# A change to a kernel

A Trainium2 kernel in Tile. Each change is traced through the code before it is run; then its result is given, and at the end why.

## The reference

~~~python
import numpy as np
import jax
import jax.numpy as jnp
def _softmax(x, axis=-1):
    return jax.nn.softmax(x, axis=axis)
def _gelu(x):
    return jax.nn.gelu(x, approximate=True)
def _silu(x):
    return jax.nn.silu(x)
def _sigmoid(x):
    return jax.nn.sigmoid(x)
def _layernorm(x, axis=-1, eps=1e-5):
    m = jnp.mean(x, axis=axis, keepdims=True)
    v = jnp.var(x, axis=axis, keepdims=True)
    return (x - m) / jnp.sqrt(v + eps)
def _scatter_add(tgt, idx, src, axis=0):
    return tgt.at[idx].add(src)
def _segment_sum(src, seg, n):
    return jax.ops.segment_sum(src, seg, n)
kernel_name = 'mk_adj_preln_d1_adj_1024_03d2e8'
def setup_inputs(seed: int = 0):
    np.random.seed(seed)
    _w = jnp.asarray
    def _rec_inputs():
        import jax
        import jax.numpy as jnp
        _gk = jax.random.key(seed)
        x = 7.22e-05 + 1 * jax.random.normal(jax.random.fold_in(_gk, 1), (3327, 1024), jnp.float32)
        _a = jax.random.bernoulli(jax.random.fold_in(_gk, 2), 0.00240457, (3327, 3327))
        _a = jnp.logical_or(_a, jnp.swapaxes(_a, -1, -2))
        _a = jnp.logical_or(_a, jnp.eye(3327, dtype=bool))
        adj = _a.astype(jnp.int32)
        return x, adj
    x, adj = _rec_inputs()
    def _L0_gnn_setup():
        import jax, jax.numpy as jnp
        import numpy as np
        N, D, O = (8192, 1024, 1024)
        key = jax.random.key(seed)
        ks = jax.random.split(key, 6)
        s = 1.0 / np.sqrt(D)
        x = jax.random.normal(ks[0], (N, D), dtype=jnp.float32)
        adj = jax.random.randint(ks[1], (N, N), 0, 2, dtype=jnp.int32)
        Wf = jax.random.normal(ks[2], (D, D), dtype=jnp.float32) * s
        Wg = jax.random.normal(ks[3], (D, D), dtype=jnp.float32) * s
        W = jax.random.normal(ks[4], (D, O), dtype=jnp.float32) * s
        bf = jnp.zeros((D,), dtype=jnp.float32)
        bg = jnp.zeros((D,), dtype=jnp.float32)
        bW = jnp.zeros((O,), dtype=jnp.float32)
        return {'x': x, 'adj': adj, 'Wf': Wf, 'bf': bf, 'Wg': Wg, 'bg': bg, 'W': W, 'bW': bW}
    _L0_gnn_all = _L0_gnn_setup()
    _L0_gnn_in = {k: v for k, v in _L0_gnn_all.items() if k in ('Wf', 'bf', 'Wg', 'bg', 'W', 'bW', )}
    del _L0_gnn_all
    return {
        "x": x,
        "adj": adj,
        "L0_gnn_Wf": _L0_gnn_in["Wf"],
        "L0_gnn_bf": _L0_gnn_in["bf"],
        "L0_gnn_Wg": _L0_gnn_in["Wg"],
        "L0_gnn_bg": _L0_gnn_in["bg"],
        "L0_gnn_W": _L0_gnn_in["W"],
        "L0_gnn_bW": _L0_gnn_in["bW"],
    }
def reference(x, adj, L0_gnn_Wf, L0_gnn_bf, L0_gnn_Wg, L0_gnn_bg, L0_gnn_W, L0_gnn_bW):
    import jax
    import jax.numpy as jnp
    def _L0_gnn_ref(x, adj, Wf, bf, Wg, bg, W, bW):
        import jax, jax.numpy as jnp
        import numpy as np
        N, D, O = (8192, 1024, 1024)
        NEG = jnp.float32(-9000000000000000.0)
        f = x @ Wf + bf
        g = x @ Wg + bg
        e = jax.nn.relu(f @ g.T)
        scores = jnp.where(adj > 0, e, NEG)
        attention = jax.nn.softmax(scores, axis=1)
        x_W = x @ W + bW
        return attention @ x_W
    h = jnp.maximum(_layernorm(x, axis=-1), 0.0)
    x = x + _L0_gnn_ref(h, adj, L0_gnn_Wf, L0_gnn_bf, L0_gnn_Wg, L0_gnn_bg, L0_gnn_W, L0_gnn_bW)
    return x
~~~

## The kernel

This version passes the check below.

~~~python
from contextlib import ExitStack
import concourse.bass as bass
import concourse.tile as tile
from concourse import mybir
from concourse.masks import make_identity, make_lower_triangular, make_upper_triangular
from concourse._compat import with_exitstack
FP = mybir.dt.float32
I32 = mybir.dt.int32
AF = mybir.ActivationFunctionType
ALU = mybir.AluOpType
AX = mybir.AxisListType
PSUM = bass.MemoryType.PSUM
DRAM = bass.MemoryType.DRAM
NEG = -9000000000000000.0
BIG = 3.0e38
EPS = 1e-5
BF = mybir.dt.bfloat16
SEG = 16
KM = 40
KL = 24
MORE = 2
NBIN = 48
CAPS = [37, 25, 23, 22, 21, 21, 20, 20, 19, 19, 18, 18, 17, 17, 17, 16, 16, 15, 15, 15, 14, 14, 13, 13, 12, 11]
ORDER = [24, *range(24), 25]
ONE_CHUNK = 16
AHEAD = 3
LAG = 4
@with_exitstack
def dense_path(
    ctx: ExitStack,
    tc: tile.TileContext,
    x: bass.AP,
    adj: bass.AP,
    Wf: bass.AP,
    bf: bass.AP,
    Wg: bass.AP,
    bg: bass.AP,
    W: bass.AP,
    bW: bass.AP,
    out: bass.AP,
):
    nc = tc.nc
    N, D = x.shape
    O = W.shape[1]
    P = 128
    CB = 512
    KD = D // P
    NT = (N + P - 1) // P
    NB = (N + CB - 1) // CB
    TPB = CB // P
    OH = O // CB
    R = 2
    def rows(t):
        return min(P, N - t * P)
    def cols(b):
        return min(CB, N - b * CB)
    const = ctx.enter_context(tc.tile_pool(name="const", bufs=1))
    big = ctx.enter_context(tc.tile_pool(name="big", bufs=1))
    dram = ctx.enter_context(tc.tile_pool(name="dram", bufs=1, space=DRAM))
    ident = const.tile([P, P], FP, name="ident")
    make_identity(nc, ident)
    eps = const.tile([P, 1], FP, name="eps")
    nc.gpsimd.memset(eps, EPS)
    bf_sb = const.tile([P, KD], FP, name="bf_sb")
    bg_sb = const.tile([P, KD], FP, name="bg_sb")
    T = [big.tile([P, KD, cols(b)], FP, name=f"T{b}") for b in range(NB)]
    xw_d = [dram.tile([rows(t), O], FP, name=f"xw_d{t}") for t in range(NT)]
    fT_d = [dram.tile([P, KD, rows(t)], FP, name=f"fT_d{t}") for t in range(NT)]
    with tc.tile_pool(name="weights", bufs=2) as wpool:
        def load_weight(w, name):
            w_sb = wpool.tile([P, KD, w.shape[1]], FP, tag="w", name=name)
            for k in range(KD):
                nc.gpsimd.dma_start(w_sb[:, k, :], w[k * P : (k + 1) * P, :])
            return w_sb
        with tc.tile_pool(name="ln", bufs=3) as ln, tc.tile_pool(name="lnc", bufs=1) as lnc, tc.tile_pool(
            name="p_tr", bufs=3, space=PSUM
        ) as p_tr, tc.tile_pool(name="p_xw", bufs=4, space=PSUM) as p_xw:
            bW_sb = lnc.tile([P, O], FP, name="bW_sb")
            def normed_T(t):
                n = rows(t)
                xt = ln.tile([P, D], FP, name="xt")
                nc.sync.dma_start(xt[:n], x[t * P : t * P + n, :])
                st = ln.tile([P, D // CB, 6], FP, name="st")
                for c in range(D // CB):
                    nc.vector.bn_stats(st[:n, c, :], xt[:n, c * CB : (c + 1) * CB])
                mv = ln.tile([P, 2], FP, name="mv")
                nc.vector.bn_aggr(mv[:n], st[:n])
                rstd = ln.tile([P, 1], FP, name="rstd")
                nc.scalar.activation(rstd[:n], mv[:n, 1:2], AF.Sqrt, bias=eps[:n])
                nc.vector.reciprocal(rstd[:n], rstd[:n])
                nc.vector.tensor_scalar(
                    xt[:n], xt[:n], mv[:n, 0:1], rstd[:n], op0=ALU.subtract, op1=ALU.mult
                )
                b, c0 = t // TPB, (t % TPB) * P
                for k0 in range(0, KD, 4):
                    ps = p_tr.tile([P, 4, P], FP, name="ps_tr")
                    for k in range(4):
                        nc.tensor.transpose(
                            ps[:, k, :n], xt[:n, (k0 + k) * P : (k0 + k + 1) * P], ident[:n, :n]
                        )
                    nc.scalar.activation(T[b][:, k0 : k0 + 4, c0 : c0 + n], ps[:, :, :n], AF.Relu)
            def xw_rows(t):
                n = rows(t)
                b, c0 = t // TPB, (t % TPB) * P
                xw = ln.tile([P, O], FP, name="xw")
                for o in range(OH):
                    ps = p_xw.tile([P, CB], FP, name="ps_xw")
                    for k in range(KD):
                        nc.tensor.matmul(
                            ps[:n],
                            T[b][:, k, c0 : c0 + n],
                            W_sb[:, k, o * CB : (o + 1) * CB],
                            start=(k == 0),
                            stop=(k == KD - 1),
                        )
                    nc.vector.tensor_add(
                        xw[:n, o * CB : (o + 1) * CB], ps[:n], bW_sb[:n, o * CB : (o + 1) * CB]
                    )
                nc.sync.dma_start(xw_d[t], xw[:n])
            W_sb = load_weight(W, "W_sb")
            nc.gpsimd.dma_start(bW_sb, bass.AP(tensor=bW.tensor, offset=bW.offset, ap=[[0, P], [1, O]]))
            nc.gpsimd.dma_start(bf_sb, bf.rearrange("(k p) -> p k", p=P))
            nc.gpsimd.dma_start(bg_sb, bg.rearrange("(k p) -> p k", p=P))
            Wf_sb = load_weight(Wf, "Wf_sb")
            normed_T(0)
            for t in range(NT):
                if t + 1 < NT:
                    normed_T(t + 1)
                xw_rows(t)
        with tc.tile_pool(name="stage", bufs=2) as stage, tc.tile_pool(
            name="p_fg", bufs=8, space=PSUM
        ) as p_fg:
            def project_T(b, w_sb, bias):
                n = cols(b)
                s = stage.tile([P, KD, CB], FP, name="s")
                for d in range(KD):
                    ps = p_fg.tile([P, CB], FP, name="ps_fg")
                    for k in range(KD):
                        nc.tensor.matmul(
                            ps[:, :n],
                            w_sb[:, k, d * P : (d + 1) * P],
                            T[b][:, k, :],
                            start=(k == 0),
                            stop=(k == KD - 1),
                        )
                    nc.scalar.activation(s[:, d, :n], ps[:, :n], AF.Identity, bias=bias[:, d : d + 1])
                return s
            for b in range(NB):
                s = project_T(b, Wf_sb, bf_sb)
                for t in range(b * TPB, min(NT, (b + 1) * TPB)):
                    c0 = (t % TPB) * P
                    nc.sync.dma_start(fT_d[t], s[:, :, c0 : c0 + rows(t)])
            Wg_sb = load_weight(Wg, "Wg_sb")
            for b in range(NB):
                s = project_T(b, Wg_sb, bg_sb)
                nc.vector.tensor_copy(T[b], s[:, :, : cols(b)])
    fpool = ctx.enter_context(tc.tile_pool(name="fT", bufs=2))
    spool = ctx.enter_context(tc.tile_pool(name="scores", bufs=2))
    ptpool = ctx.enter_context(tc.tile_pool(name="PT", bufs=1))
    apool = ctx.enter_context(tc.tile_pool(name="adj", bufs=3))
    mpool = ctx.enter_context(tc.tile_pool(name="limit", bufs=2))
    xwpool = ctx.enter_context(tc.tile_pool(name="xw", bufs=4))
    opool = ctx.enter_context(tc.tile_pool(name="res", bufs=2))
    small = ctx.enter_context(tc.tile_pool(name="small", bufs=4))
    p_s = ctx.enter_context(tc.tile_pool(name="p_s", bufs=2, space=PSUM))
    p_t = ctx.enter_context(tc.tile_pool(name="p_t", bufs=2, space=PSUM))
    p_o = ctx.enter_context(tc.tile_pool(name="p_o", bufs=1, space=PSUM))
    def attention(t):
        n = rows(t)
        fT = fpool.tile([P, KD, P], FP, name="fT")
        nc.sync.dma_start(fT[:, :, :n], fT_d[t])
        S = spool.tile([P, N], FP, name="S")
        mx = small.tile([P, NB], FP, name="mx")
        for b in range(NB):
            w = cols(b)
            a = apool.tile([P, CB], I32, name="a")
            nc.gpsimd.dma_start(a[:n, :w], adj[t * P : t * P + n, b * CB : b * CB + w])
            lim = mpool.tile([P, CB], FP, name="lim")
            nc.vector.tensor_scalar(lim[:n, :w], a[:n, :w], 0.0, BIG, op0=ALU.is_gt, op1=ALU.mult)
            nc.vector.tensor_scalar(lim[:n, :w], lim[:n, :w], NEG, None, op0=ALU.add)
            ps = p_s.tile([P, CB], FP, name="ps_s")
            for k in range(KD):
                nc.tensor.matmul(
                    ps[:n, :w], fT[:, k, :n], T[b][:, k, :], start=(k == 0), stop=(k == KD - 1)
                )
            sb = S[:n, b * CB : b * CB + w]
            nc.vector.scalar_tensor_tensor(sb, ps[:n, :w], 0.0, lim[:n, :w], op0=ALU.max, op1=ALU.min)
            nc.vector.tensor_reduce(mx[:n, b : b + 1], sb, AX.X, ALU.max)
        nmx = small.tile([P, 1], FP, name="nmx")
        nc.vector.tensor_reduce(nmx[:n], mx[:n], AX.X, ALU.max, negate=True)
        rs = small.tile([P, 1], FP, name="rs")
        nc.scalar.activation(S[:n], S[:n], AF.Exp, bias=nmx[:n], accum_out=rs[:n])
        nc.vector.reciprocal(rs[:n], rs[:n])
        return S, rs
    def transpose(t, S, PT):
        n = rows(t)
        c0 = (t % R) * P
        for g, j0 in enumerate(range(0, NT, 4)):
            js = range(j0, min(NT, j0 + 4))
            ps = p_t.tile([P, 4, P], FP, name="ps_t")
            for j in js:
                nc.tensor.transpose(
                    ps[: rows(j), j - j0, :n], S[:n, j * P : j * P + rows(j)], ident[:n, :n]
                )
            full = sum(rows(j) == P for j in js)
            for m, i0, i1 in ((P, 0, full), (rows(js[-1]), full, len(js))):
                if i1 > i0:
                    to, of = PT[:m, j0 + i0 : j0 + i1, c0 : c0 + n], ps[:m, i0:i1, :n]
                    if g % 2:
                        nc.scalar.copy(to, of)
                    else:
                        nc.vector.tensor_copy(to, of)
    def output(ts, PT, rss):
        acc = {
            (t, o): p_o.tile([P, CB], FP, name=f"acc{t % R}_{o}") for t in ts for o in range(OH)
        }
        for j in range(NT):
            m = rows(j)
            xw = xwpool.tile([P, O], FP, name="xw2")
            nc.sync.dma_start(xw[:m], xw_d[j])
            for t in ts:
                n = rows(t)
                c0 = (t % R) * P
                for o in range(OH):
                    nc.tensor.matmul(
                        acc[t, o][:n],
                        PT[:m, j, c0 : c0 + n],
                        xw[:m, o * CB : (o + 1) * CB],
                        start=(j == 0),
                        stop=(j == NT - 1),
                    )
        for t in ts:
            n = rows(t)
            r = opool.tile([P, O], FP, name="r")
            nc.gpsimd.dma_start(r[:n], x[t * P : t * P + n, :])
            for o in range(OH):
                ro = r[:n, o * CB : (o + 1) * CB]
                nc.vector.scalar_tensor_tensor(
                    ro, acc[t, o][:n], rss[t][:n], ro, op0=ALU.mult, op1=ALU.add
                )
            nc.gpsimd.dma_start(out[t * P : t * P + n, :], r[:n])
    S, rss = {}, {}
    PT = None
    for t in range(NT + 1):
        if t < NT:
            S[t], rss[t] = attention(t)
        if t:
            u = t - 1
            if u % R == 0:
                PT = ptpool.tile([P, NT, R * P], FP, name="PT")
            transpose(u, S[u], PT)
            if u % R == R - 1 or u == NT - 1:
                output(range(u - u % R, u + 1), PT, rss)
@with_exitstack
def edge_path(ctx: ExitStack, tc: tile.TileContext, x, adj, Wf, bf, Wg, bg, W, bW, out, flag):
    nc = tc.nc
    N, D = x.shape
    O = W.shape[1]
    P = 128
    CB = 512
    KD = D // P
    QB = 342
    QW = 3 * QB
    NT = (N + P - 1) // P
    OH = O // CB
    SW = -(-N // SEG)
    PW = KL + 1
    def rows(t):
        return min(P, N - t * P)
    def pieces(t):
        n = rows(t)
        m = n - n % 16
        return [(0, m), (m, n - m)] if 0 < m < n else [(0, n)]
    const = ctx.enter_context(tc.tile_pool(name="const", bufs=1))
    wts = ctx.enter_context(tc.tile_pool(name="wts", bufs=1))
    dram = ctx.enter_context(tc.tile_pool(name="dram", bufs=1, space=DRAM))
    hd = dram.tile([N, D], FP, name="hd")
    pd = dram.tile([N, PW], I32, name="pd")
    cd = dram.tile([N, SEG * 8], FP, name="cd")
    ident = const.tile([P, P], FP, name="ident")
    make_identity(nc, ident)
    iotak = const.tile([P, KM], FP, name="iotak")
    nc.gpsimd.iota(iotak, pattern=[[1, KM]], base=0, channel_multiplier=0, allow_small_or_imprecise_dtypes=True)
    bads = const.tile([P, 3], FP, name="bads")
    nc.gpsimd.memset(bads, 0.0)
    perm = const.tile([P, NT], I32, name="perm")
    final = const.tile([P, 1], I32, name="final")
    A_sb = wts.tile([P, KD, QW], FP, name="A_sb")
    vb = wts.tile([P, QW], FP, name="vb")
    with ExitStack() as part1:
        pool1 = lambda name, bufs, **kw: part1.enter_context(tc.tile_pool(name=name, bufs=bufs, **kw))
        c1 = pool1("c1", 1)
        wrow = pool1("wrow", 2)
        wT = pool1("wT", 2)
        ln = pool1("ln", 6)
        lnj = pool1("lnj", 1)
        kpool = pool1("key", 5)
        cpool = pool1("cand", 2)
        candp = pool1("candp", 4)
        p_tr = pool1("p_tr", 2, space=PSUM)
        p_mm = pool1("p_mm", 4, space=PSUM)
        p_c = pool1("p_c", 1, space=PSUM)
        eps = c1.tile([P, 1], FP, name="eps")
        nc.gpsimd.memset(eps, EPS)
        HW = SEG // 2 * SW
        iotaj = c1.tile([P, HW], FP, name="iotaj")
        nc.gpsimd.iota(iotaj, pattern=[[1, HW]], base=1, channel_multiplier=0, allow_small_or_imprecise_dtypes=True)
        iotap = c1.tile([P, P], FP, name="iotap")
        nc.gpsimd.iota(iotap, pattern=[[1, P]], base=0, channel_multiplier=0, allow_small_or_imprecise_dtypes=True)
        held = p_c.tile([P, NBIN + KL + SEG * 8], FP, name="held")
        iotad, lst, pos = held[:, :NBIN], held[:, NBIN : NBIN + KL], held[:, NBIN + KL :]
        nc.vector.tensor_copy(iotad, iotap[:, :NBIN])
        part = c1.tile([P, 1], FP, name="part_no")
        nc.gpsimd.iota(part, pattern=[[0, 1]], base=0, channel_multiplier=1, allow_small_or_imprecise_dtypes=True)
        tri = c1.tile([P, P], BF, name="tri")
        make_upper_triangular(nc, tri, val=1.0, diag=False)
        low = c1.tile([P, P], BF, name="low")
        make_lower_triangular(nc, low, val=1.0, diag=True)
        onesd = c1.tile([P, NBIN], FP, name="onesd")
        nc.gpsimd.memset(onesd, 1.0)
        pay = c1.tile([P, NT, PW], I32, name="pay")
        deg = pay.bitcast(FP)[:, :, KL]
        half = c1.tile([P, 1], FP, name="half")
        cnt = c1.tile([P, NT], FP, name="cnt")
        rp = c1.tile([P, NT], FP, name="rp")
        oh = c1.tile([P, NT, NBIN], BF, name="oh")
        nc.gpsimd.memset(deg, 1.0)
        nc.gpsimd.memset(cnt, 1.0)
        nc.gpsimd.memset(rp, float(P * 2 * NT))
        nc.gpsimd.memset(oh[:, NT - 1, :], 0.0)
        pre = p_c.tile([P, NBIN], FP, name="pre")
        rs, xs, stats, cands = {}, {}, {}, {}
        def load(t):
            n = rows(t)
            r = rs[t] = kpool.tile([P, N], FP, name="r")
            xt = xs[t] = ln.tile([P, D], FP, name="xt")
            for b, m in pieces(t):
                nc.sync.dma_start(r.bitcast(I32)[b : b + m], adj[t * P + b : t * P + b + m, :])
            for b, m in pieces(t):
                nc.sync.dma_start(xt[b : b + m], x[t * P + b : t * P + b + m, :])
        def degrees(t):
            n, r = rows(t), rs[t]
            a = r.bitcast(I32)
            for i, (b, e) in enumerate([(0, HW), (HW, N)] if t >= NT - 2 else [(0, N)]):
                to = deg[:n, t : t + 1] if not i else half[:n]
                nc.scalar.activation(r[:n, b:e], a[:n, b:e], AF.Sign, accum_out=to)
                if i:
                    nc.scalar.activation(deg[:n, t : t + 1], deg[:n, t : t + 1], AF.Identity, bias=half[:n])
        def keys(t):
            n, r = rows(t), rs[t]
            for b, e in ((0, HW), (HW, N)):
                nc.gpsimd.tensor_mul(r[:n, b:e], r[:n, b:e], iotaj[:n, : e - b])
        def measured(t):
            n, xt = rows(t), xs[t]
            stats[t] = ln.tile([P, 1], FP, name="nmr"), ln.tile([P, 1], FP, name="rstd")
            if t % 2:
                st = lnj.tile([P, D // CB, 6], FP, name="st")
                for c in range(D // CB):
                    nc.vector.bn_stats(st[:n, c, :], xt[:n, c * CB : (c + 1) * CB])
                xs[t, 0] = mv = ln.tile([P, 2], FP, name="mv")
                nc.vector.bn_aggr(mv[:n], st[:n])
        def rooted(t):
            n, xt = rows(t), xs[t]
            nmr, rstd = stats[t]
            if t % 2:
                mv = xs[t, 0]
                nc.scalar.activation(nmr[:n], mv[:n, 0:1], AF.Copy, scale=-1.0)
                nc.scalar.activation(rstd[:n], mv[:n, 1:2], AF.Sqrt, bias=eps[:n])
            else:
                sums = lnj.tile([P, 2], FP, name="sums")
                j = lnj.tile([P, D], BF, name="lnj")
                nc.scalar.activation(j[:n], xt[:n], AF.Copy, accum_out=sums[:n, 0:1])
                nc.scalar.activation(nmr[:n], sums[:n, 0:1], AF.Copy, scale=-1.0 / D)
                j = lnj.tile([P, D], BF, name="lnj")
                nc.scalar.activation(j[:n], xt[:n], AF.Square, bias=nmr[:n], accum_out=sums[:n, 1:2])
                nc.scalar.activation(rstd[:n], sums[:n, 1:2], AF.Sqrt, bias=eps[:n], scale=1.0 / D)
        def inverted(t):
            rstd = stats[t][1]
            nc.vector.reciprocal(rstd[: rows(t)], rstd[: rows(t)])
        def scaled(t):
            n, xt = rows(t), xs[t]
            nmr, rstd = stats[t]
            nc.scalar.activation(nmr[:n], nmr[:n], AF.Copy, scale=rstd[:n])
            nc.scalar.activation(xt[:n], xt[:n], AF.Relu, bias=nmr[:n], scale=rstd[:n])
            for b, m in pieces(t):
                nc.scalar.dma_start(hd[t * P + b : t * P + b + m, :], xt[b : b + m])
        def left(t):
            for b, m in pieces(t):
                nc.scalar.dma_start(cd[t * P + b : t * P + b + m, :], cands[t][b : b + m])
        def edges(t):
            n, r = rows(t), rs[t]
            cand = cands[t] = candp.tile([P, SEG * 8], FP, name="cand")
            for s in range(SEG):
                nc.vector.max(cand[:n, s * 8 : s * 8 + 8], r[:n, s * SW : min(N, (s + 1) * SW)])
            nc.vector.tensor_scalar(
                pos[:n], cand[:n], 0.0, None, op0=ALU.is_gt, op1=ALU.add, accum_out=cnt[:n, t : t + 1]
            )
            upper = slice(SEG // 2 * 8, None)
            nc.vector.scalar_tensor_tensor(
                cand[:n, upper], pos[:n, upper], float(HW), cand[:n, upper], op0=ALU.mult, op1=ALU.add
            )
            for i in range(0, KL, 8):
                nc.vector.max(lst[:n, i : i + 8], cand[:n])
                if i + 8 < KL:
                    nc.vector.match_replace(cand[:n], lst[:n, i : i + 8], cand[:n], 0.0)
            nc.vector.tensor_scalar(pay[:n, t, :KL], lst[:n], 1.0, -1.0, op0=ALU.max, op1=ALU.add)
            nc.vector.tensor_scalar(oh[:n, t, :], iotad[:n], deg[:n, t : t + 1], None, op0=ALU.is_equal)
        def counted(t):
            n = rows(t)
            nc.tensor.matmul(pre, tri, oh[:, t, :], start=(t == 0), stop=False, skip_group_check=True)
            hit = cpool.tile([P, NBIN], FP, name="hit")
            nc.vector.scalar_tensor_tensor(
                hit[:n], pre[:n], 1.0, oh[:n, t, :], op0=ALU.mult, op1=ALU.mult, accum_out=rp[:n, t : t + 1]
            )
            nc.tensor.matmul(pre, low, oh[:, t, :], start=False, stop=(t == NT - 1), skip_group_check=True)
        def store_lists(t0, t1):
            full = min(t1, N // P)
            if full > t0:
                nc.scalar.dma_start(
                    pd[t0 * P : full * P, :].rearrange("(t p) k -> p t k", p=P), pay[:, t0:full, :]
                )
            if t1 > full:
                for b, m in pieces(full):
                    nc.scalar.dma_start(pd[full * P + b : full * P + b + m, :], pay[b : b + m, full, :])
        WgT = c1.tile([P, KD, QW], FP, name="WgT")
        bfT = c1.tile([P, KD], FP, name="bfT")
        bgT = c1.tile([P, KD], FP, name="bgT")
        nc.gpsimd.memset(WgT[:, :, D:], 0.0)
        nc.gpsimd.dma_start(bfT, bf.rearrange("(k p) -> p k", p=P))
        nc.gpsimd.dma_start(bgT, bg.rearrange("(k p) -> p k", p=P))
        nc.gpsimd.tensor_copy(WgT[:, :, D], bgT)
        emptied = []
        def empty(which):
            for e in [e for e in emptied if which(e)]:
                emptied.remove(e)
                e[2]()
        def transposed(t, to, wr):
            for g in range(0, KD, 4):
                ps = p_tr.tile([P, 4, P], FP, name="ps_tr")
                for k in range(4):
                    nc.tensor.transpose(ps[:, k, :], wr[:, (g + k) * P : (g + k + 1) * P], ident)
                emptied.append((t, to, lambda g=g, ps=ps: nc.scalar.copy(to[:, g : g + 4, :], ps)))
        def making_A():
            WfTs = {}
            def load_Wf(t, c):
                WfTs[c] = WfT = wT.tile([P, KD, P], FP, name="WfT")
                if c == KD:
                    nc.scalar.copy(WfT, bfT[:, :, None].to_broadcast([P, KD, P]))
                    return
                wr = wrow.tile([P, D], FP, name="wr")
                nc.sync.dma_start(wr, Wf[c * P : (c + 1) * P, :])
                transposed(t, WfT, wr)
            def product(t, c, o):
                empty(lambda e: e[1] is WfTs[c])
                ps = p_mm.tile([P, CB], FP, name="ps_A")
                for k in range(KD):
                    nc.tensor.matmul(
                        ps[:, :QB], WfTs[c][:, k, :], WgT[:, k, o : o + QB], start=(k == 0), stop=(k == KD - 1)
                    )
                to = A_sb[:, c, o : o + QB] if c < KD else vb[:, o : o + QB]
                emptied.append((t + 1, ps, lambda: nc.scalar.copy(to, ps[:, :QB])))
            load_Wf((yield), 0)
            for c in range(KD + 1):
                product((yield), c, 0)
                product((yield), c, QB)
                if c < KD:
                    load_Wf((yield), c + 1)
                product((yield), c, 2 * QB)
        making, steps = making_A(), 0
        next(making)
        NSTEP, T0, T1 = 4 * (KD + 1), KD // 2, NT - 1
        for i in range(NT + 3):
            empty(lambda e: e[0] < i)
            if i < NT:
                load(i)
                if i < T0:
                    for c in (2 * i, 2 * i + 1):
                        wr = wrow.tile([P, D], FP, name="wr")
                        nc.sync.dma_start(wr, Wg[c * P : (c + 1) * P, :])
                        transposed(i, WgT[:, :, c * P : (c + 1) * P], wr)
                degrees(i)
                keys(i)
                measured(i)
            late = NT - 2
            if i - 3 < late and i >= 3:
                scaled(i - 3)
            if i >= NT:
                for t in range(late, NT) if i == NT else ():
                    inverted(t)
                    scaled(t)
            if i < NT and (i % 2 == 0 or i >= late):
                rooted(i)
            if i and (i - 1) % 2 and i - 1 < late:
                rooted(i - 1)
            if i and i <= NT:
                edges(i - 1)
                if i - 1 < late:
                    inverted(i - 1)
            if i >= 3:
                left(i - 3)
            if i > LAG and i <= NT:
                counted(i - 1 - LAG)
            if i >= 7 and i % 4 == 3:
                store_lists(i - 7, i - 3)
            while T0 <= i < T1 and steps * (T1 - T0) < NSTEP * (i + 1 - T0):
                try:
                    making.send(i)
                except StopIteration:
                    pass
                steps += 1
        for t in range(NT - LAG, NT):
            counted(t)
        store_lists(24, NT)
        caps = c1.tile([P, NT], FP, name="caps")
        for i, cap in enumerate(CAPS):
            nc.gpsimd.memset(caps[:, i : i + 1], float(cap))
        incl = c1.tile([P, NBIN], FP, name="incl")
        nc.vector.tensor_tensor_scan(incl, onesd, pre, 0.0, op0=ALU.mult, op1=ALU.add)
        nc.vector.tensor_scalar(incl, incl, -1.0, float(N), op0=ALU.mult, op1=ALU.add)
        above = kpool.tile([P, N], FP, name="r")[:, : NT * NBIN].rearrange("p (t d) -> p t d", d=NBIN)
        nc.vector.tensor_mul(above, oh, incl[:, None, :].to_broadcast([P, NT, NBIN]))
        rank = c1.tile([P, NT], FP, name="rank")
        nc.vector.tensor_reduce(rank, above, AX.X, ALU.add)
        ranki = c1.tile([P, NT], I32, name="ranki")
        nc.vector.tensor_add(ranki, rank, rp)
        lo = c1.tile([P, NT], I32, name="lo")
        nc.vector.tensor_scalar(lo, ranki, P - 1, None, op0=ALU.bitwise_and)
        hi = c1.tile([P, NT], I32, name="hi")
        nc.vector.tensor_scalar(hi, ranki, 7, None, op0=ALU.logical_shift_right)
        ohp = kpool.tile([P, N], FP, name="r").bitcast(BF)[:, : NT * P].rearrange("p (t d) -> p t d", d=P)
        nc.vector.tensor_tensor(
            ohp, lo[:, :, None].to_broadcast([P, NT, P]), iotap[:, None, :].to_broadcast([P, NT, P]), op=ALU.is_equal
        )
        ohs = c1.tile([P, NT, NT], BF, name="ohs")
        nc.vector.tensor_tensor(
            ohs, hi[:, :, None].to_broadcast([P, NT, NT]), iotap[:, None, :NT].to_broadcast([P, NT, NT]), op=ALU.is_equal
        )
        place = c1.tile([P, NT, 2, NT], BF, name="place")
        nc.vector.tensor_tensor(
            place[:, :, 0, :], ohs, iotap[:, :NT, None].to_broadcast([P, NT, NT]), op=ALU.mult
        )
        nc.vector.tensor_scalar(place[:, :, 1, :], ohs, part, None, op0=ALU.mult)
        ps = p_mm.tile([P, CB], FP, name="ps_A")
        for t in range(NT):
            nc.tensor.matmul(
                ps[:, : 2 * NT], ohp[:, t, :], place[:, t, :, :].rearrange("p a s -> p (a s)"),
                start=(t == 0), stop=(t == NT - 1),
            )
        tens = c1.tile([P, NT], FP, name="tens")
        nc.vector.tensor_copy(tens, ps[:, NT : 2 * NT])
        nc.vector.scalar_tensor_tensor(tens, ps[:, :NT], float(P), tens, op0=ALU.mult, op1=ALU.add)
        nc.vector.tensor_scalar(perm, tens, float(N - 1), None, op0=ALU.min)
        over = c1.tile([P, 1], FP, name="over")
        nc.vector.tensor_scalar(over, part, float(rows(NT - 1)), float(N), op0=ALU.is_ge, op1=ALU.mult)
        nc.vector.tensor_tensor(final, perm[:, NT - 1 : NT], over, op=ALU.add)
        ne = c1.tile([P, NT], FP, name="ne")
        nc.vector.tensor_tensor(ne, deg, cnt, op=ALU.not_equal)
        nc.vector.tensor_reduce(bads[:, 0:1], ne, AX.X, ALU.max)
        nc.vector.tensor_scalar(ne, deg, 1.0, None, op0=ALU.is_lt)
        nc.vector.tensor_reduce(bads[:, 1:2], ne, AX.X, ALU.max)
        slots = c1.tile([P, NT, NT], BF, name="slots")
        nc.vector.tensor_tensor(slots, ohs, caps[:, None, :].to_broadcast([P, NT, NT]), op=ALU.mult)
        has = c1.tile([P, NT], FP, name="has")
        nc.vector.tensor_reduce(has, slots, AX.X, ALU.add)
        nc.vector.scalar_tensor_tensor(ne, has, 1.0, deg, op0=ALU.max, op1=ALU.is_lt)
        nc.vector.tensor_reduce(bads[:, 2:3], ne, AX.X, ALU.max)
    W_sb = ctx.enter_context(tc.tile_pool(name="W", bufs=1)).tile([P, KD, O], FP, name="W_sb")
    nc.sync.dma_start(W_sb, W.rearrange("(k p) o -> p k o", p=P))
    bWb = ctx.enter_context(tc.tile_pool(name="bW", bufs=1)).tile([P, O], FP, name="bWb")
    nc.sync.dma_start(bWb, bW[None, :].to_broadcast([P, O]))
    psp = ctx.enter_context(tc.tile_pool(name="ps", bufs=2))
    gpool = ctx.enter_context(tc.tile_pool(name="G", bufs=25))
    mpool = ctx.enter_context(tc.tile_pool(name="more", bufs=1))
    hpool = ctx.enter_context(tc.tile_pool(name="hp", bufs=1))
    qpool = ctx.enter_context(tc.tile_pool(name="q", bufs=2))
    hTpool = ctx.enter_context(tc.tile_pool(name="hT", bufs=1))
    yTpool = ctx.enter_context(tc.tile_pool(name="yT", bufs=1))
    xpool = ctx.enter_context(tc.tile_pool(name="xp", bufs=2))
    jpool = ctx.enter_context(tc.tile_pool(name="junk", bufs=1))
    small = ctx.enter_context(tc.tile_pool(name="small", bufs=2))
    p_q = ctx.enter_context(tc.tile_pool(name="p_q", bufs=2, space=PSUM))
    p_t = ctx.enter_context(tc.tile_pool(name="p_t", bufs=2, space=PSUM))
    p_y = ctx.enter_context(tc.tile_pool(name="p_y", bufs=1, space=PSUM))
    p_o = ctx.enter_context(tc.tile_pool(name="p_o", bufs=2, space=PSUM))
    def gather(to, table, idx, **kw):
        return nc.gpsimd.indirect_dma_start(
            out=to,
            out_offset=None,
            in_=table,
            in_offset=bass.IndirectOffsetOnAxis(ap=idx, axis=0),
            **kw,
        )
    def transposed2(to, of):
        for g in range(0, KD, 4):
            ps = p_t.tile([P, 4, P], FP, name="ps_t")
            for k in range(4):
                nc.tensor.transpose(ps[:, k, :], of[:, (g + k) * P : (g + k + 1) * P], ident)
            nc.scalar.copy(to[:, g : g + 4, :], ps)
    st = {}
    banks = {}
    def filled(pool, name, row, w, at):
        ps = pool.tile([P, CB], FP, name=name)
        if at < 2:
            nc.tensor.matmul(ps, ident, A_sb[:, 0, :CB], start=True, stop=True)
        o = at * w % row.shape[1]
        nc.scalar.copy(ps[:, :w], row[:, o : o + w])
        banks[name, at] = ps
    for at in range(2):
        filled(p_q, "ps_q", vb, QB, at)
        filled(p_o, "ps_o", bWb, CB, at)
    def prepare(s):
        e = st[s] = {}
        pi = psp.tile([P, PW], I32, name="pi")
        gather(pi, pd[:, :], perm[:, s : s + 1])
        hp = gpool.tile([P, D], FP, name="G") if s == ORDER[1] else hpool.tile([P, D], FP, name="hp")
        gather(hp, hd[:, :], perm[:, s : s + 1])
        hT = hTpool.tile([P, KD, P], FP, name="hT")
        transposed2(hT, hp)
        q = e["q"] = qpool.tile([P, QW], FP, name="q")
        for i, o in enumerate(range(0, QW, QB)):
            at = 3 * ORDER.index(s) + i
            ps = banks.pop(("ps_q", at))
            for k in range(KD):
                nc.tensor.matmul(
                    ps[:, :QB], hT[:, k, :], A_sb[:, k, o : o + QB], start=False, stop=(k == KD - 1),
                    skip_group_check=True,
                )
            nc.scalar.copy(q[:, o : o + QB], ps[:, :QB])
            if at + 2 < 3 * NT:
                filled(p_q, "ps_q", vb, QB, at + 2)
        df = pi.bitcast(FP)[:, KL : KL + 1]
        mask = e["mask"] = small.tile([P, KM], FP, name="mask")
        nc.vector.tensor_scalar(mask, iotak, df, NEG, op0=ALU.is_ge, op1=ALU.mult)
        e["sc"] = small.tile([P, KM], FP, name="sc")
        if s == NT - 1:
            e["x"] = gpool.tile([P, O], FP, name="G")
            gather(e["x"], x[:, :], perm[:, s : s + 1])
        e["edges"] = [pi[:, k : k + 1] for k in range(KL)]
        if s >= MORE:
            return
        ct = xpool.tile([P, O], FP, name="res")[:, : SEG * 8]
        gather(ct, cd[:, :], perm[:, s : s + 1])
        found = mpool.tile([P, KM - KL + 8], FP, name="found")
        for i in range(0, KM - KL + 8, 8):
            nc.vector.max(found[:, i : i + 8], ct)
            if i < KM - KL:
                nc.vector.match_replace(ct, found[:, i : i + 8], ct, 0.0)
        more = mpool.tile([P, KM - KL], I32, name="more")
        nc.vector.tensor_scalar(more, found[:, 8:], 1.0, -1.0, op0=ALU.max, op1=ALU.add)
        e["edges"] += [more[:, k : k + 1] for k in range(KM - KL)]
    G = {}
    def dot(s, k):
        e = st[s]
        g = G[s, k] = gpool.tile([P, D], FP, name="G")
        st["gathered"] = gather(g, hd[:, :], e["edges"][k])
        junk = jpool.tile([P, D], BF, name="junk")
        nc.vector.tensor_tensor_reduce(
            junk, g, e["q"][:, :D], 1.0, e["q"][:, D : D + 1], op0=ALU.mult, op1=ALU.add,
            accum_out=e["sc"][:, k : k + 1],
        )
    def dots_of_first(s, cap):
        e = st[s]
        for k in range(cap):
            G[s, k] = gpool.tile([P, D], FP, name="G")
            st["gathered"] = gather(G[s, k], hd[:, :], e["edges"][k])
        sums = mpool.tile([P, 3, cap], FP, name="sums")
        for i, o in enumerate(range(0, D, QB)):
            w = min(QB, D - o)
            for k in range(cap):
                junk = jpool.tile([P, D], BF, name="junk")
                nc.vector.tensor_tensor_reduce(
                    junk[:, :w], G[s, k][:, o : o + w], e["q"][:, o : o + w], 1.0,
                    e["q"][:, D : D + 1] if o + w == D else 0.0, op0=ALU.mult, op1=ALU.add,
                    accum_out=sums[:, i, k : k + 1],
                )
        nc.vector.tensor_reduce(e["sc"][:, :cap], sums.rearrange("p c k -> p k c"), AX.X, ALU.add)
    def softmax(s, k0, k1, last):
        e = st[s]
        sc = e["sc"][:, k0:k1]
        nc.vector.scalar_tensor_tensor(sc, sc, 0.0, e["mask"][:, k0:k1], op0=ALU.max, op1=ALU.add)
        nm = small.tile([P, 1], FP, name="nm")
        nc.vector.tensor_reduce(nm, sc, AX.X, ALU.max, negate=True)
        if k0:
            nc.vector.tensor_tensor(nm, nm, e["nm"], op=ALU.min)
        l = small.tile([P, 1], FP, name="l")
        nc.scalar.activation(sc, sc, AF.Exp, bias=nm, accum_out=l)
        if k0:
            al = small.tile([P, 1], FP, name="al")
            nc.scalar.activation(al, e["nm"], AF.Exp, bias=nm, scale=-1.0)
            nc.vector.scalar_tensor_tensor(l, e["l"], al, l, op0=ALU.mult, op1=ALU.add)
        if last:
            rs = small.tile([P, 1], FP, name="rs")
            nc.vector.reciprocal(rs, l)
            if k0:
                nc.vector.tensor_tensor(al, al, rs, op=ALU.mult)
            nc.vector.tensor_scalar(sc, sc, rs, None, op0=ALU.mult)
        if k0:
            nc.scalar.activation(e["y"], e["y"], AF.Copy, scale=al)
        e["nm"], e["l"] = nm, l
    def on_tensor(s, k0, k1):
        m = min(max(0, CAPS[s] - 12), k1 - k0 - 2) if s != ORDER[0] else (k1 - k0) // 2
        ks = range(max(k0, 1), k1)
        return [k for i, k in enumerate(ks) if (i + 1) * m // len(ks) > i * m // len(ks)]
    def sum_transposed(e, g, first, last):
        if first:
            e["yT"] = p_y.tile([P, KD, P], FP, name="yT_ps")
        for c in range(KD):
            nc.tensor.matmul(
                e["yT"][:, c, :], g[:, c * P : (c + 1) * P], ident, is_transpose=True,
                start=(first and c % 4 == 0), stop=(last and c % 4 == 3), skip_group_check=True,
            )
    def combine(s, k0, k1, last):
        e = st[s]
        if not k0:
            e["y"] = G[s, 0]
        y = e["y"]
        e["first"] = True
        pe = on_tensor(s, k0, k1) if last else []
        for k in range(k0, k1):
            p = e["sc"][:, k : k + 1]
            g = G[s, k]
            if k in pe:
                nc.scalar.activation(g, g, AF.Copy, scale=p)
                sum_transposed(e, g, e["first"], False)
                e["first"] = False
            elif k == 0:
                nc.scalar.activation(y, y, AF.Copy, scale=p)
            else:
                nc.vector.scalar_tensor_tensor(y, g, p, y, op0=ALU.mult, op1=ALU.add)
    def project(s):
        e = st[s]
        yT = yTpool.tile([P, KD, P], FP, name="yT")
        sum_transposed(e, e["y"], e["first"], True)
        for g in range(0, KD, 4):
            nc.scalar.copy(yT[:, g : g + 4, :], e["yT"][:, g : g + 4, :])
        r = e["r"] = xpool.tile([P, O], FP, name="res")
        for o in range(OH):
            at = OH * ORDER.index(s) + o
            ps = banks.pop(("ps_o", at))
            for k in range(KD):
                nc.tensor.matmul(
                    ps, yT[:, k, :], W_sb[:, k, o * CB : (o + 1) * CB], start=False, stop=(k == KD - 1),
                    skip_group_check=True,
                )
            if s == NT - 1:
                nc.vector.tensor_tensor(
                    r[:, o * CB : (o + 1) * CB], ps, e["x"][:, o * CB : (o + 1) * CB], op=ALU.add
                )
                continue
            nc.scalar.copy(r[:, o * CB : (o + 1) * CB], ps)
            if at + 2 < OH * NT:
                filled(p_o, "ps_o", bWb, CB, at + 2)
        if s < NT - 1:
            gather(r, x[:, :], perm[:, s : s + 1], compute_op=ALU.add)
    def finish(s):
        with tc.issue_after(st["gathered"].ins):
            ins = nc.gpsimd.indirect_dma_start(
                out=out[:, :],
                out_offset=bass.IndirectOffsetOnAxis(ap=perm[:, s : s + 1] if s < N // P else final, axis=0),
                in_=st[s]["r"],
                in_offset=None,
                bounds_check=None if s < N // P else N - 1,
                oob_is_err=s < N // P,
            )
        tc.declare_no_dep(ins.ins, group="results", reason="other rows")
        tc.add_to_no_dep_group("results", ins.ins)
    def failed():
        worst = small.tile([P, 1], FP, name="bad")
        nc.vector.tensor_reduce(worst, bads, AX.X, ALU.max)
        onesf = small.tile([P, 1], FP, name="onesf")
        nc.vector.memset(onesf, 1.0)
        ps = p_t.tile([P, 4, P], FP, name="ps_t")[:, 0, :]
        nc.tensor.matmul(ps[0:1, 0:1], worst, onesf, start=True, stop=True)
        nc.vector.tensor_copy(flag[0:1, 0:1], ps[0:1, 0:1])
        return nc.values_load(flag[0:1, 0:1], min_val=0, max_val=1 << 20)
    units = []
    for s in ORDER:
        cap = CAPS[s]
        half = (cap + 1) // 2
        units += [(s, 0, half), (s, half, cap)] if cap > ONE_CHUNK else [(s, 0, cap)]
    done = set()
    def dots(s, ks):
        for k in ks:
            if (s, k) not in done:
                done.add((s, k))
                dot(s, k)
    prepare(ORDER[0])
    prepare(ORDER[1])
    dots_of_first(ORDER[0], CAPS[ORDER[0]])
    done.update((ORDER[0], k) for k in range(CAPS[ORDER[0]]))
    for i, (s, k0, k1) in enumerate(units):
        last = k1 == CAPS[s]
        at = ORDER.index(s)
        dots(s, range(k0, k1))
        softmax(s, k0, k1, last)
        if i + 1 < len(units):
            s2, a, b = units[i + 1]
            dots(s2, range(a, min(b, a + AHEAD)))
        if last and at:
            finish(ORDER[at - 1])
        combine(s, k0, k1, last)
        if last:
            project(s)
            if at + 2 < NT:
                prepare(ORDER[at + 2])
            if at + 2 == NT - 1:
                bad = failed()
    finish(ORDER[-1])
    return bad
def kernel_body(tc: tile.TileContext, x, adj, Wf, bf, Wg, bg, W, bW, out):
    nc = tc.nc
    with tc.tile_pool(name="flag", bufs=1) as fpool:
        flag = fpool.tile([1, 1], I32, name="flag")
        bad = edge_path(tc, x, adj, Wf, bf, Wg, bg, W, bW, out, flag)
        with tc.If(bad > 0):
            dense_path(tc, x, adj, Wf, bf, Wg, bg, W, bW, out)
_INS = [
    "x", "adj", "L0_gnn_Wf", "L0_gnn_bf", "L0_gnn_Wg", "L0_gnn_bg", "L0_gnn_W", "L0_gnn_bW",
]
def kernel(**inputs):
    import numpy as _np
    import concourse.bacc as _bacc
    import concourse.tile as _tile
    from concourse import mybir as _mybir
    from concourse.bass_utils import run_bass_kernel_spmd as _run
    nc = _bacc.Bacc("TRN2", target_bir_lowering=False, num_devices=1)
    arrays, args = {}, []
    for name in _INS:
        a = _np.ascontiguousarray(inputs[name])
        arrays[f"in_{name}_dram"] = a
        args.append(nc.dram_tensor(f"in_{name}_dram", a.shape, _mybir.dt.from_np(a.dtype), kind="ExternalInput").ap())
    x = arrays["in_x_dram"]
    args.append(nc.dram_tensor("out_0_dram", x.shape, _mybir.dt.from_np(x.dtype), kind="ExternalOutput").ap())
    with _tile.TileContext(nc) as tc:
        kernel_body(tc, *args)
    r = _run(nc, [arrays], core_ids=[0])
    return r.results[0]["out_0_dram"]
~~~

## The check

Each version is built for the chip and then run in the instruction-level simulator with its race detector on. The run must end, and the outputs must be finite and agree with the reference within bounds. A version can fail by a data race, a semaphore race, a deadlock, NaN or inf, wrong values, a read of memory that it has not written, or a refusal by the build. The simulator fills memory that was never written with NaN and refuses most reads of bytes that still belong to an earlier tile. Tile gives a tile its slot at its first write; tiles of one tag take their slots in the order in which the code first writes them, while other ready work may be reordered; a deadlock over slots is found when the kernel is built.

## Change 1, to the kernel above

~~~diff
--- before.py
+++ after.py
@@ -307,8 +307,11 @@
         nc.gpsimd.iota(iotaj, pattern=[[1, HW]], base=1, channel_multiplier=0, allow_small_or_imprecise_dtypes=True)
         iotap = c1.tile([P, P], FP, name="iotap")
         nc.gpsimd.iota(iotap, pattern=[[1, P]], base=0, channel_multiplier=0, allow_small_or_imprecise_dtypes=True)
-        held = p_c.tile([P, NBIN + KL + SEG * 8], FP, name="held")
-        iotad, lst, pos = held[:, :NBIN], held[:, NBIN : NBIN + KL], held[:, NBIN + KL :]
+        SL = (SEG - 1) * SW
+        held = p_c.tile([P, NBIN + KL + SEG * 8 + N - SL], FP, name="held")
+        iotad, lst, pos = held[:, :NBIN], held[:, NBIN : NBIN + KL], held[:, NBIN + KL : NBIN + KL + SEG * 8]
+        iotal = held[:, NBIN + KL + SEG * 8 :]
+        nc.vector.tensor_copy(iotal, iotaj[:, SL - HW : N - HW])
         nc.vector.tensor_copy(iotad, iotap[:, :NBIN])
         part = c1.tile([P, 1], FP, name="part_no")
         nc.gpsimd.iota(part, pattern=[[0, 1]], base=0, channel_multiplier=1, allow_small_or_imprecise_dtypes=True)
@@ -348,7 +351,7 @@
                     nc.scalar.activation(deg[:n, t : t + 1], deg[:n, t : t + 1], AF.Identity, bias=half[:n])
         def keys(t):
             n, r = rows(t), rs[t]
-            for b, e in ((0, HW), (HW, N)):
+            for b, e in ((0, HW), (HW, SL)):
                 nc.gpsimd.tensor_mul(r[:n, b:e], r[:n, b:e], iotaj[:n, : e - b])
         def measured(t):
             n, xt = rows(t), xs[t]
@@ -390,6 +393,7 @@
         def edges(t):
             n, r = rows(t), rs[t]
             cand = cands[t] = candp.tile([P, SEG * 8], FP, name="cand")
+            nc.vector.tensor_mul(r[:n, SL:], r[:n, SL:], iotal[:n])
             for s in range(SEG):
                 nc.vector.max(cand[:n, s * 8 : s * 8 + 8], r[:n, s * SW : min(N, (s + 1) * SW)])
             nc.vector.tensor_scalar(
@@ -468,16 +472,15 @@
                 product((yield), c, 2 * QB)
         making, steps = making_A(), 0
         next(making)
-        NSTEP, T0, T1 = 4 * (KD + 1), KD // 2, NT - 1
+        NSTEP, T0, T1 = 4 * (KD + 1), KD, NT + 2
         for i in range(NT + 3):
             empty(lambda e: e[0] < i)
             if i < NT:
                 load(i)
-                if i < T0:
-                    for c in (2 * i, 2 * i + 1):
-                        wr = wrow.tile([P, D], FP, name="wr")
-                        nc.sync.dma_start(wr, Wg[c * P : (c + 1) * P, :])
-                        transposed(i, WgT[:, :, c * P : (c + 1) * P], wr)
+                if i < KD:
+                    wr = wrow.tile([P, D], FP, name="wr")
+                    nc.sync.dma_start(wr, Wg[i * P : (i + 1) * P, :])
+                    transposed(i, WgT[:, :, i * P : (i + 1) * P], wr)
                 degrees(i)
                 keys(i)
                 measured(i)
@@ -511,6 +514,7 @@
         for t in range(NT - LAG, NT):
             counted(t)
         store_lists(24, NT)
+        empty(lambda e: True)
         caps = c1.tile([P, NT], FP, name="caps")
         for i, cap in enumerate(CAPS):
             nc.gpsimd.memset(caps[:, i : i + 1], float(cap))
~~~

### Trace

1. The hunks in order.
 - Hunk 1: `held` (pool `p_c`, PSUM, bufs=1) grows by N - SL columns. `pos` gets an explicit end. New view `iotal` is filled by a VectorE copy from `iotaj`.
 - Hunk 2: `keys` on GpSimd stops at SL instead of N.
 - Hunk 3: `edges` gains a VectorE `tensor_mul` of `r[:n, SL:]` with `iotal`.
 - Hunk 4: T0 goes from 4 to 8 and T1 from 26 to NT+2; the Wg load becomes one block per trip for 8 trips.
 - Hunk 5: `empty(lambda e: True)` after the loop, before `caps`.

2. Sizes. N=3327, P=128, NT=26 (25*128=3200, last tile 127 rows). SEG=16, SW=ceil(3327/16)=208 (16*208=3328). HW=8*208=1664. SL=15*208=3120. N-SL=207. `held` has 48+24+128+207=407 fp32 columns, 1628 bytes, under one 2 KiB bank. The old size was 200 columns, also one bank. PSUM banks: `p_tr` 2, `p_mm` 4, `p_c` two tags (`held`, `pre`) 2; total 8. Padding to a bank leaves the count unchanged.

3. `nc.vector.tensor_copy(iotal, iotaj[:, SL - HW : N - HW])`: SL-HW=1456, N-HW=1663, so 207 columns, within iotaj's 1664. `iotaj` column c holds c+1, so iotal column j holds 1457+j. Old `keys` second half multiplied r[:, 1664+c] by c+1; at column 3120+j, c=1456+j gives 1457+j. Values match. `iotaj` is written by the iota on GpSimd just above the allocation; Tile orders the copy behind it. Output is fp32 in PSUM, source SBUF: legal for VectorE.

4. Slices of `held`: iotad 0:48, lst 48:72, pos 72:200, iotal 200:407. `pos` must be 128 wide and is. With the old open slice it would have grown, but it is closed now. `cand` slice upper = 64:128 matches `pos[:n, upper]`.

5. Hunk 2: second piece (1664, 3120), e-b=1456, `iotaj[:n, :1456]`. Fine. Columns 3120:3327 stay as Sign values from `degrees` (0 or 1) until `edges`. Does anything read `r` between? `degrees` writes all of r before. For `t >= NT-2` it splits (0,HW),(HW,N); both still cover SL:. `edges(t)` runs on trip t+1, after `degrees(t)` in code order, so the new multiply reads the Sign output.

6. Hunk 3: `nc.vector.tensor_mul(r[:n, SL:], r[:n, SL:], iotal[:n])`. Inputs: r in SBUF, iotal in PSUM. Only one PSUM tensor input, as the Trainium skill's PSUM page allows. Widths 207 and 207. r is [P, N], so `SL:` ends at 3327. In-place equal addresses are an elementwise read-then-write, and tensor_tensor has no 2-port mode. The two SBUF inputs rule is not touched: one SBUF input starting at partition 0. The last segment, s=15: 3120 to min(3327,3328), exactly the multiplied range. Segments 0..14 end at 3120, keyed by GpSimd. All segments are keyed before `max`.

7. Does VectorE reading `held` meet another engine in the bank? All of iotad, lst, pos, iotal are accessed by `nc.vector` only. `edges`' `nc.vector.tensor_scalar(pay..., lst...)` too. So the bank has one engine. The same-engine read of iotal follows a write far earlier, and Tile inserts the semaphore. GpSimd never takes `held`; `keys` uses `iotaj` in SBUF.

8. Does another instruction use two PSUM inputs? `scalar_tensor_tensor(cand, pos, HW, cand)` has one. `match_replace(cand, lst, cand)` is unchanged. None added.

9. Hunk 4, Wg. For i in 0..7, block i is loaded into `wr` and transposed into `WgT[:, :, i*P:(i+1)*P]`. KD=8 blocks cover columns 0..1023. Columns 1024:1026 are memset, and column 1024 then gets bgT. QW=1026. The emptied entries carry t=i, flushed on trip i+1 by `empty(lambda e: e[0] < i)`. `p_tr` has 2 slots and each transposed call takes 2 tiles. Trip 0, however: did `next(making)` run `load_Wf`? The generator's first statement is `load_Wf((yield), 0)`, so it stops at the yield with nothing issued. Trip 0 Wg takes both slots; trip 1 begins with empty, which queues both copies, then takes both slots again. In the old code two blocks per trip took four tiles before any copy was emitted, yet it built; could that be a slot deadlock only because copies were later in code? Slots wait on release, and a release depends on all accessors; ACT's copies depend only on transposes, while scalar work may be reordered by Tile, so no cycle arose. The new form asks less.

10. Making steps: NSTEP=36, T0=8, T1=28, T1-T0=20. Condition `T0 <= i < T1 and steps*20 < 36*(i+1-8)`. At i=8: steps<1.8, so 2 sends. i=27: limit 36*20/20=36, so steps reach 36. The loop goes to i=NT+2=28, so i=27 is reached, and sends after i=NT-1 are now made at i=26 and 27. The generator body: `load_Wf` on send 1, then per c: product, product, load, product: 8*4 + 3 = 35 for c=0..8, total 36 sends. The 36th completes the final product and raises StopIteration, caught. All products issued.

11. Wg entries must be emptied before the first product reads WgT. Last Wg block at trip 7 has t=7; trip 8 begins with empty of e[0]<8, emitting both copies. Then send(8): load_Wf(8,0), then product c=0 at o=0 emits `empty(e[1] is WfTs[0])` and reads WgT[:, :, 0:342], all written. Good; at i=8 the order of `empty` at the top precedes the sends at the bottom.

12. Remaining emptied entries after the loop. Products at i=26 append t=27, flushed when e[0]<i, i.e. at i=28. Products at i=27 append t=28, which needs i=29; there is none. So A_sb/vb parts from trip 27 would be unwritten without hunk 5. Hunk 5 `empty(lambda e: True)` flushes them. How many sends at i=27? steps after i=26: limit 36*19/20=34.2, so 35 steps; i=27 does 1 (the last). That is product(8, 2*QB) into vb[:, 684:1026], flushed by hunk 5. load_Wf's transposes are flushed by the trip flush or by product's own filter: c=7 load precedes product(7). c=8 load uses the bf broadcast copy with no emptied entry. All complete.

13. Product slots: `p_mm` tag "ps_A", 4 slots. Up to 2 products per trip, flushed at t+1 < i, so two trips later. At i=8, 2 sends: load and product 1. Product entries carry t+1, so those of trip i flush at trip i+2. Outstanding before a flush: trips i and i+1, at most 4. Trip increments: 1.8 per trip, i.e. mostly 2; worst two trips at most 4 products, and then trip i+2's empty frees trip i's before new ones. Four slots cover that. In the old code it was 36/22=1.64 per trip with the same bound. After the loop, `ps = p_mm.tile(... "ps_A")` comes after the flush in code, so its slot predecessor has a recorded reader. Good.

14. Lifetime of `wT` (2 slots) and `wrow` (2 slots). `load_Wf(c+1)` occurs before the third product of c; WfT c and c+1 live together: 2 slots. c+2's WfT first write is its emptied copy, emitted by product(c+2, 0)'s filter or the trip flush, after product (c, 2). Order holds. `p_tr` slots: load_Wf takes 2 tiles per block; the next load is after the trip flush or the intervening product flushes them. The wr for trips 8+ follows Wg's.

15. Late trips: does anything else in i=26, 27 conflict? At i=26: scaled(23), inverted/scaled late, edges(25), left(23), counted(21), then sends. `pre` matmuls on PE interleave with product matmuls in different banks (p_c against p_mm). The `pre` group has skip_group_check and its own bank; no clearing across banks.

16. `kpool` 5 slots of tag "r": `r` of tile t is released after edges(t), as before; the new multiply lies inside edges before the maxes. `above` and `ohp` reuse the tag later; same order. `above` is fully written in its used extent.

17. Does moving A's products later break part 2? `filled(p_q, ...)` reads vb and A_sb[:,0,:512] after part1; `filled` lines come after the flush. Freed PSUM of part1 is reused by p_q and others; every product tile's reader is emitted before the pool closes.

18. SBUF growth: none; iotal is in PSUM. Key precision: integers up to 1663 times 0/1 in fp32 on VectorE, exact. `deg` counts are unaffected because the Sign accumulation precedes keys.

19. Weighing. The riskiest new accesses are the last product's copy into vb, closed by `empty(lambda e: True)`, and the `iotal` multiply, closed by the index match in step 3 and the single-engine bank in step 7. No fault emerged; the residual doubt is a slot ordering the build might reject. The forecast is a pass.

Verdict before the run: it passes the check (chance of passing: 88 in 100).

### Result

The version passed the check. It also gave the right result on a Trainium2 chip.

## Why change 1 passed

A near version read memory that it had not written, or went out of bounds:

~~~text
RuntimeError: Attempt to read data for sbuf tensor vb_82 (id: 13) accessed memory that's uninitialized
~~~

From that version to this one:

~~~diff
--- before.py
+++ after.py
@@ -515,4 +515,5 @@
             counted(t)
         store_lists(24, NT)
+        empty(lambda e: True)
         caps = c1.tile([P, NT], FP, name="caps")
         for i, cap in enumerate(CAPS):
~~~

The risk is the deferred copies. `product` only appends its PSUM-to-SBUF copy to `emptied` with tag `t + 1`, and the loop top emits entries with `e[0] < i`.

With `T0, T1 = KD, NT + 2` the sends run from i=8 to i=27. After i=26, 35 sends are done (`steps * 20 < 684`); i=27 makes the 36th, `product(…, 8, 2 * QB)`. Its entry has tag 28. The last trip is i=28, and 28 < 28 is false, so the loop never emits it. That copy is the only writer of `vb[:, 684:1026]`.

`empty(lambda e: True)` after the loop emits it. The near version lacks that line. Its message names `vb_82`, read while uninitialized. The likely reader is `filled(p_q, "ps_q", vb, QB, 2)`, called in the first `prepare`, where `o = 2 * 342 % 1026 = 684`; at 0 and 1 read columns that were written.

Before the change `T1` was 25: the last sends came at i=24, with tag 25, and were flushed at i=26.

The rule comes from the code, confirmed by the message: a closure left in a list issues no instruction. The moved multiply is sound too: `iotal[j]` holds 1457+j, the key formerly used at column 3120+j.

The trace in hindsight. Step 12 decided it: one send at i=27, tag 28, no trip 29, so hunk 5 must write `vb[:, 684:1026]`. The near version's message confirms this.

Step 1 is false in "T1 from 26": the old `NT - 1` is 25. Step 13 is false in "36/22=1.64": the old rate is 36/(25-4), or 36/21=1.71. Neither changes the verdict, since the bound of four open products holds. Step 14 is too broad in "c+2's WfT first write is its emptied copy": for c+2=8 it is the broadcast copy inside `load_Wf`, which still comes after the last product of c=6.

Step 9 partly rested on a guess about how Tile reorders the scalar copies. The pass settles the doubt left in step 19, a slot ordering the build might reject, for this version.

To carry over. When work whose copies are deferred to later trips is moved toward a loop's end, compute the tag of the last entry and check that a trip or a final flush after it still emits the copy before its first reader.
